# A change to a kernel

A Trainium2 kernel in raw Bass. Each change is traced through the code before it is run; then its result is given, and at the end why.

## The inputs

From the reference program:

~~~python
kernel_name = 'mk_gnn_resnorm_d2_gnn_r8_30dd6c'
~~~

The reference program's inputs, by name, type and shape:

~~~text
x: float32 [6250, 128]
src: int32 [106250]
dst: int32 [106250]
edge_attr_3: float32 [106250, 3]
edge_type_4: int32 [106250]
edge_weight: float32 [106250]
L0_gnn_W_up0: float32 [32, 32]
L0_gnn_W_up1: float32 [32, 32]
L0_gnn_mlp_w0: float32 [8, 64]
L0_gnn_mlp_b0: float32 [64]
L0_gnn_mlp_w1: float32 [64, 64]
L0_gnn_mlp_b1: float32 [64]
L0_gnn_mlp_w2: float32 [64, 128]
L0_gnn_mlp_b2: float32 [128]
L0_gnn_W_out0: float32 [64, 32]
L0_gnn_W_out1: float32 [64, 32]
L1_gnn_W1: float32 [4, 256, 128]
L1_gnn_b1: float32 [4, 128]
L1_gnn_W2: float32 [4, 128, 128]
L1_gnn_b2: float32 [4, 128]
L1_gnn_attn_w: float32 [4, 256]
L1_gnn_attn_b: float32 [4]
L1_gnn_w_ih: float32 [384, 128]
L1_gnn_w_hh: float32 [384, 128]
L1_gnn_b_ih: float32 [384]
L1_gnn_b_hh: float32 [384]
L1_gnn_ln_gamma: float32 [128]
L1_gnn_ln_beta: float32 [128]
~~~

## The kernel

This version passes the check below. Parts that the changes do not touch are left out, as marked.

~~~python
import concourse.bass as bass
from concourse import mybir
from concourse.alu_op_type import AluOpType as ALU
from contextlib import ExitStack
P = 128
N = 6250
E = 106250
H = 128
MUL = 32
NB = 8
T = 4
WIN = 32
TPS = 8
PPS = TPS // 2
SLOTS = 4
STEPS = -(-E // (P * TPS))
TILES = STEPS * TPS
LTILES = TILES + 2 * TPS
NT = -(-N // P)
# ... lines 20 to 22 left out
GRP = 7
NG = NT // GRP
PW = H + 1
HID = 64
ECH = 16
SPC = STEPS // (ECH // 2)
HALF = P * TPS // 2
LN_EPS = 1e-5
OUT_OF_RANGE = 1024.0
UN = 2 * P
# ... lines 33 to 50 left out
class Own:
    def __init__(self, eng, sem):
        self.eng, self.sem, self.n = eng, sem, 0
    def did(self, ins):
        self.n += 1
        ins.then_inc(self.sem, 1)
        return self.n
    def then(self, ins):
        self.eng.wait_ge(self.sem, self.did(ins))
class Mem:
    def __init__(self, nc, ctx):
        self.nc, self.ctx = nc, ctx
    def sb(self, name, shape, dt=f32):
        return self.ctx.enter_context(self.nc.sbuf_tensor(name, shape, dt))
    def ps(self, name, shape, dt=f32):
        return self.ctx.enter_context(self.nc.psum_tensor(name, shape, dt))
    def sem(self, name):
        return self.ctx.enter_context(self.nc.semaphore(name))
    def sems(self, name, n):
        return [self.sem(f"{name}{k}") for k in range(n)]
def build(nc, a, out):
    top = ExitStack()
    with top:
        m = Mem(nc, top)
        k = dict(
# ... lines 76 to 80 left out
            typef=m.sb("typef", [P, LTILES]),
            start=m.sb("start", [1, LTILES // 2], i32),
            n_left=m.sb("n_left", [1, 2], i32),
            zero=m.sb("zero", [P, 512]),
            part=m.sb("part", [P, 1]),
# ... lines 86 to 92 stand in the diff
            key_row=nc.dram_tensor("key_row_d", [STEPS + 2, TPS * P], bf16).ap(),
            x1=nc.dram_tensor("x1_d", [NP, H], f32).ap(),
            x1_t=nc.dram_tensor("x1_t_d", [P, CHUNKS * CH * P], f32).ap(),
            p_tab=nc.dram_tensor("p_tab_d", [NP * T, PW], f32).ap(),
            q_tab=nc.dram_tensor("q_tab_d", [CHUNKS * CH * P * T, PW], f32).ap(),
        )
        later = update_weights(nc, m)
        with ExitStack() as until_edges1:
# ... lines 101 to 109 stand in the diff
        leftover1(nc, a, k, dram, later, out)
def layer0_weights(nc, m):
    return dict(
        w0=m.sb("w0", [2 * NB, P]), b0=m.sb("b0", [P, 1]),
        w1=m.sb("w1", [P, P]), b1=m.sb("b1", [P, 1]),
        w2=m.sb("w2", [P, 2 * P]),
        b2=m.sb("b2", [3, 4 * P], bf16), ones=m.sb("ones", [3, P], bf16),
        y=m.sb("y", [P, TILES, 3]),
        dloc=m.sb("dloc0", [P, LTILES]),
# ... lines 119 to 124 stand in the diff
        att_b=m.sb("att_b", [3, T]), w_p=m.sb("w_p", [P, T, PW]),
    )
def update_weights(nc, m):
    return dict(
        w2=m.sb("w2_1", [P, T, H]), b2=m.sb("b2_1", [P, H]), w_ih=m.sb("w_ih", [P, 3 * H]),
# ... lines 130 to 153 left out
def load_later(e, a, w, v, sem):
# ... lines 155 to 168 left out
    pairs += [(w["b2"][WIN * p:WIN * p + T, :], a["b2"]) for p in range(PPS)]
    for to, source in pairs:
        e.dma_start(to, source).then_inc(sem, 16)
    return len(pairs)
def split3(e, own, src, hi, mid, lo, rest):
    own.then(e.tensor_copy(hi, src))
    own.then(e.tensor_tensor(rest, src, hi, ALU.subtract))
# ... lines 176 to 182 stand in the diff
        cols = SPC * HALF
        at = 2 * NACC0
        emb = acc[:, at:at + cols]
        vec = acc[:, at + cols:at + cols + 3 * TILES].rearrange("p (t c) -> p t c", c=3)
        vec2 = acc[:, at + cols + 3 * TILES:at + cols + 6 * TILES].rearrange("p (t c) -> p t c", c=3)
        spans = [slice(lo * HALF, hi * HALF) for lo, hi in ((0, SPC // 2), (SPC // 2, SPC))]
        src_i, dst_i, type_i = (m.sb(n, [P, LTILES], i32) for n in ("src_i", "dst_i", "type_i"))
        start_i = m.sb("start_i", [P, LTILES // 2], i32)
        dstf, hit = (m.sb(n, [P, LTILES]) for n in ("dstf", "hit"))
# ... lines 192 to 195 left out
        p_idx, q_idx = src_i[:].bitcast(u32), dst_i[:].bitcast(u32)
# ... lines 197 to 204 left out
        key_r = acc[0:rows, 2 * row + PPS:keys].bitcast(bf16)
        ld_row, row_ok, row_st = m.sem("ld_row"), m.sem("row_ok"), m.sem("row_st")
        centre_i, centre = m.sb("centre_i", [P, 1], i32), m.sb("centre", [P, 1])
# ... lines 208 to 210 left out
        XT, BANKS = GRP * P, 3
        def in_order(group, chunk):
            for g in range(SLOTS):
                group(g)
            for s in range(SPC):
                chunk(s)
                if s % 2 and SLOTS + s // 2 < NG:
# ... lines 218 to 225 stand in the diff
            "ld_len", "ld_dst", "ld_type", "ld_src", "ld_start", "ld_wide", "ld_vec", "ld_w", "ld_up", "ld_b2"))
        ld_x = m.sems("ld_x", SLOTS)
        up_clear, w_clear, gate = (m.sem(n) for n in ("up_clear", "w_clear", "gate"))
        v_own, s_own, g_own = (m.sem(n) for n in ("v_own", "s_own", "g_own"))
        len_ok, len_st, exp_ok, norm_ok, root_ok, hits_ok, count_ok, idx_ok = (m.sem(n) for n in (
            "len_ok", "len_st", "exp_ok", "norm_ok", "root_ok", "hits_ok", "count_ok", "idx_ok"))
        emb_st, stored, mm_ok, tab_ok = (m.sem(n) for n in ("emb_st", "stored", "mm_ok", "tab_ok"))
        tab_st = m.sems("tab_st", 2)
        wide_mm, row_clear, centre_ok = (m.sem(n) for n in ("wide_mm", "row_clear", "centre_ok"))
        with nc.Block() as block:
            @block.sync
            def _(e):
# ... lines 238 to 240 left out
                for u in range(SLOTS):
                    e.dma_start(w["idx"][:, u, :], a["src"].bitcast(u32)[:, u * TPS:(u + 1) * TPS])\
                        .then_inc(w["idx_in"][u], 16)
# ... lines 244 to 247 left out
                e.dma_start(emb[0:ECH, :], dram["length"]).then_inc(ld_wide, 16)
                e.wait_ge(w_clear, 3)
                for half in range(2):
                    lo, hi = HID * half, HID * (half + 1)
                    e.dma_start(w["w0"][NB * half:NB * (half + 1), lo:hi], a["mlp_w0"]).then_inc(ld_w, 16)
                    e.dma_start(w["w1"][lo:hi, lo:hi], a["mlp_w1"]).then_inc(ld_w, 16)
                    e.dma_start(w["w2"][lo:hi, P * half:P * (half + 1)], a["mlp_w2"]).then_inc(ld_w, 16)
                    e.dma_start(w["b0"][lo:hi, :], a["mlp_b0"]).then_inc(ld_w, 16)
                    e.dma_start(w["b1"][lo:hi, :], a["mlp_b1"]).then_inc(ld_w, 16)
# ... lines 257 to 264 left out
                for n, span in enumerate(spans):
                    e.wait_ge(exp_ok, n + 1)
                    first, steps = span.start // HALF, (span.stop - span.start) // HALF
                    for g in range(ECH // 2):
                        at_step = SPC * g + first
# ... lines 270 to 281 stand in the diff
            def _(e):
# ... lines 283 to 292 left out
                def node_rows(g):
                    e.wait_ge(mm_ok, g + 1)
                    if g + SLOTS < NG:
# ... lines 296 to 298 left out
                    e.activation(tab[:, g % 2], ps_m[:, g % 2, 0:GRP, :], ACT.Copy, scale=float(MUL) ** -0.5)\
                        .then_inc(tab_ok, 1)
                def square(s):
# ... lines 302 to 308 stand in the diff
                e.activation(norm2[:], norm2[:], ACT.Sqrt).then_inc(root_ok, 1)
# ... lines 310 to 315 stand in the diff
                e.memset(w_up[:], 0.0).then_inc(up_clear, 1)
                own.then(e.iota(centre_i[:], pattern=[[0, 1]], base=0, channel_multiplier=1))
                own.then(e.memset(of_row[:], 1.0))
                own.then(e.affine_select(out=of_row[:], in_=of_row[:], compare_op=ALU.is_ge, fill=0.0, base=0,
                                         pattern=[[1, P]], channel_multiplier=-NB))
                e.affine_select(out=of_row[:], in_=of_row[:], compare_op=ALU.is_ge, fill=0.0, base=NB - 1,
                                pattern=[[-1, P]], channel_multiplier=NB).then_inc(row_clear, 1)
# ... lines 323 to 331 left out
                e.memset(w["w0"][:], 0.0).then_inc(w_clear, 1)
                e.memset(w["w1"][:], 0.0).then_inc(w_clear, 1)
# ... lines 334 to 339 left out
                node0_g = dram["node0"].rearrange("(p t) f -> p t f", p=P)
                for g in range(NG):
                    e.wait_ge(tab_ok, g + 1)
                    e.sem_inc(gate, 1)
                    e.dma_start(node0_g[:, g * GRP:(g + 1) * GRP, :], tab[:, g % 2])\
                        .then_inc(tab_st[g % 2], 16)
# ... lines 346 to 352 stand in the diff
            @block.vector
            def _(e):
# ... lines 355 to 357 left out
                own.then(e.tensor_scalar(beyond, length, 1.0, OUT_OF_RANGE, ALU.is_gt, ALU.mult))
                e.scalar_tensor_tensor(length, length, 0.0, beyond, ALU.max, ALU.add).then_inc(len_ok, 1)
                e.wait_ge(g_own, 8)
                own.then(e.tensor_scalar(centre_i[:], centre_i[:], NB - 1, None, ALU.bitwise_and))
                e.tensor_scalar(centre[:], centre_i[:], -1.0, None, ALU.mult).then_inc(centre_ok, 1)
                own.then(e.tensor_scalar(over_i[:], over_i[:], P - SLOTS, None, ALU.bitwise_and))
                own.then(e.tensor_scalar(over_r[:], over_i[:], float(UN // SLOTS), -2.0 * UN, ALU.mult, ALU.add))
                own.then(e.tensor_scalar(over_r[:], over_r[:], float(LAST), None, ALU.min))
                own.did(e.tensor_scalar(full_r[:], k["part"][:], float(CH * P), float(CH * P - WIN), ALU.mult, ALU.add))
                own.did(e.memset(one[:], 1.0))
                e.memset(w["ones"][:], 1.0)
                e.wait_ge(ld_dst, 16)
                e.wait_ge(ld_start, 16)
                own.did(e.tensor_copy(dstf[:], dst_i[:]))
                own.then(e.tensor_copy(startf[:], start_i[:]))
                pairs = "p (g t) -> p g t"
                of_step = startf[:].rearrange("p (j q) -> p j q", q=PPS)[:, :, 0]
                own.then(e.scalar_tensor_tensor(startf[:], past, float(LAST), startf[:], ALU.min, ALU.max))
                own.then(e.tensor_tensor(startf[:], startf[:], hit[:, 0:LTILES // 2], ALU.min))
                own.did(e.tensor_copy(k["start"][:], startf[0:1, :]))
                own.did(e.tensor_tensor(w["dloc"][:].rearrange(pairs, t=TPS), dstf[:].rearrange(pairs, t=TPS),
# ... lines 379 to 385 left out
                own.did(e.tensor_scalar(w["w0"][:], w["w0"][:], float(NB) ** 0.5, None, ALU.mult))
# ... lines 387 to 389 left out
                for r in range(3):
                    own.then(e.tensor_scalar(b2_of[:, r:r + 1], k["part"][0:3, :], float(r), None, ALU.is_equal))
                own.then(e.tensor_scalar(w["b2"][:], b2_parts[0][:], b2_of[:, 0:1], None, ALU.mult))
# ... lines 393 to 398 stand in the diff
                own.then(e.tensor_scalar(norm2[:], norm2[:], 3.0 ** 0.5, None, ALU.mult))
                own.did(e.tensor_tensor(w["y"][:], vec, spread(norm2[:], 2, 3), ALU.mult))
                e.wait_ge(ld_type, 16)
                own.then(e.tensor_copy(k["typef"][:], type_i[:]))
                e.wait_ge(ld_src, 16)
                own.did(e.scalar_tensor_tensor(p_idx, src_i[:], float(T), k["typef"][:], ALU.mult, ALU.add))
                own.did(e.scalar_tensor_tensor(q_idx, dstf[:], float(T), k["typef"][:], ALU.mult, ALU.add))
                e.sem_inc(idx_ok, 1)
                e.wait_ge(ld_row, 16 * 3)
                own.then(e.tensor_scalar(start_r.bitcast(i32), start_r.bitcast(i32), over_r[0:rows, :], full_r[0:rows, :],
                                         ALU.max, ALU.min))
# ... lines 410 to 412 left out
                e.scalar_tensor_tensor(key_r, dst_r, float(T), type_r.bitcast(i32), ALU.mult, ALU.add)\
                    .then_inc(row_ok, 1)
                own.did(e.scalar_tensor_tensor(k["key"][:], k["typef"][:], float(WIN), k["dloc"][:],
                                               ALU.mult, ALU.add))
# ... lines 417 to 420 left out
                e.sem_inc(hits_ok, 1)
                own.then(e.scalar_tensor_tensor(k["key"][:], k["key"][:], 1.0, hit[:], ALU.add, ALU.mult))
                own.did(e.tensor_scalar(k["key"][:], k["key"][:], 1.0, None, ALU.subtract))
                e.wait_ge(row_st, 16)
# ... lines 425 to 428 left out
            def _(e):
                def node_rows(g):
                    e.wait_ge(ld_x[g % SLOTS], 16 * (g // SLOTS + 1))
                    if g >= 2:
                        e.wait_ge(tab_ok, g - 1)
                    for t in range(GRP):
                        last = e.matmul(ps_m[:, g % 2, t, :], x_t[g % SLOTS][:, t * P:(t + 1) * P], w_up[:],
                                        start=True, stop=True)
                    last.then_inc(mm_ok, 1)
                def widen(s):
                    if s == 0:
                        e.wait_ge(row_clear, 1)
# ... lines 441 to 450 stand in the diff
    return [e.alloc_register(f"{tag}_start{p}") for p in range(PPS)]
# ... lines 452 to 454 left out
def gather_step(e, idx, table, buf, landed, h):
    for t in range(TPS):
        e.indirect_dma_start(
            out=buf[:, h, t, :], out_offset=None, in_=table,
            in_offset=bass.IndirectOffsetOnAxis(ap=idx[:, h, t:t + 1], axis=0),
        ).then_inc(landed[h], 16)
def gather_loop(e, idx, idx_in, table, buf, landed, used, gate, first=0):
    slots = len(landed)
    with e.Fori(first, STEPS // slots) as i:
        for h in range(slots):
            e.wait_ge(idx_in[h], i * 16 + 16)
            e.sem_inc(gate, 1)
            e.wait_ge(used, i * slots + (h + 1))
            e.sem_inc(gate, 1)
# ... lines 469 to 471 left out
def layer0_mlp3(e, w, h2, ps_w):
    for bank in range(2):
        e.matmul(ps_w[:, 4 * bank:4 * bank + 4, :], w["ones"][:], w["b2"][:], start=True, stop=False)
    for t in range(PPS):
        last = e.matmul(ps_w[:, 2 * t:2 * t + 2, :], h2[:, t * P:(t + 1) * P], w["w2"][:], start=False,
                        stop=t % 2 == 1)
    return last
class Messages:
# ... lines 480 to 494 left out
    def w3_product(self, e, wt):
        return e.tensor_tensor(self.cols[1][:, :, 3, :], wt[:, :, 3, :], self.vy[:, :, 0, :], ALU.mult)
    def by_component(self, e, tile, y):
        for c in range(3):
            last = e.activation(self.cols[1][:, tile, c, :], self.ws[:, tile, :], ACT.Copy, scale=y[:, c:c + 1])
# ... lines 500 to 522 stand in the diff
            m.sem(n + "_0") for n in ("o_mm", "x_ld", "x_used", "own_x", "gate_x", "var_ok", "root_ok", "x1_ok",
                                      "t_mm", "t_ok", "p_mm", "p_even", "p_odd"))
        x1_st, xt_st, p_st, pad_st = (m.sem(n + "_0") for n in ("x1_st", "xt_st", "p_st", "pad_st"))
# ... lines 526 to 532 left out
        ends = [ps_h[:], ps_w[:, 0, 4:8, :].rearrange("p t f -> p (t f)"), ps_x[:],
                ps_w[:, 1, 4:8, :].rearrange("p t f -> p (t f)"), ps_w[:, 0, 0:4, :].rearrange("p t f -> p (t f)"),
                ps_w[:, 1, 0:4, :].rearrange("p t f -> p (t f)")]
        with nc.Block() as block:
            @block.sync
            def _(e):
# ... lines 539 to 546 stand in the diff
                    e.sem_inc(gate_x, 1)
                    e.dma_start(v["x_in"], x_g[:, bass.ds(g * UB, UB), :]).then_inc(x_ld, 16)
                def store_tables(g):
                    e.wait_ge(p_even, g * 2 + 2)
                    e.sem_inc(gate_x, 1)
                    e.wait_ge(p_odd, g * 2 + 3)
                    e.sem_inc(gate_x, 1)
                    e.dma_start(p_g[:, bass.ds(g * UB, UB), :], v["p_buf"]).then_inc(p_st, 16)
                def store_x1(g):
                    e.wait_ge(x1_ok, g + 1)
                    e.sem_inc(gate_x, 1)
                    e.dma_start(x1_g[:, bass.ds(g * UB, UB), :], v["x1"]).then_inc(x1_st, 16)
                def store_x1_t(g):
                    e.wait_ge(t_ok, g + 1)
                    e.sem_inc(gate_x, 1)
# ... lines 562 to 569 stand in the diff
                        if before and u == 1:
                            store_tables(i - (LAG + 1))
                        if unit and u == 2:
                            if not last:
                                load_x(i - (LAG - 1))
                            store_x1(i - LAG)
# ... lines 576 to 582 stand in the diff
                for s in (x1_st, xt_st, p_st):
                    e.sem_inc(s, 16)
# ... lines 585 to 597 left out
                for t in range(END):
                    e.wait_ge(p_even, 2 * UNITS + 1 + t)
                    e.wait_ge(p_odd, 2 * UNITS + 2 + t)
# ... lines 601 to 618 stand in the diff
                                                    .rearrange("p t c -> p (t c)"))
                    return last
                CLEAR = (T * NACC - v["end"]) // (LAG * SLOTS)
                assert CLEAR * LAG * SLOTS == T * NACC - v["end"]
                def clear_high(j):
                    e.activation(k["acc"][:, bass.ds(j * CLEAR + v["end"], CLEAR)],
                                 k["zero"][:, 0:1].to_broadcast([P, CLEAR]), ACT.Copy)
                def copy_sums(g, added):
                    e.wait_ge(acc_own, added + 2)
                    e.wait_ge(o_mm, g + 1)
                    e.sem_inc(gate_x, 1)
                    e.activation(v["sums"], acc[:, :, bass.ds(g * UN, UN)], ACT.Copy).then_inc(sums_ok, 1)
                def clear_sums(g):
                    e.wait_ge(sums_ok, g + 1)
                    e.sem_inc(gate_x, 1)
                    e.activation(acc[:, :, bass.ds(g * UN, UN)], k["zero"][:].rearrange("p (b n) -> p b n", b=2),
                                 ACT.Copy)
                def root(value, n):
                    e.preload_act_table(ACT.Sqrt)
                    e.wait_ge(var_ok, value)
                    e.activation(rstd[:, 0:n], rstd[:, 0:n], ACT.Sqrt).then_inc(root_ok, 1)
                def nodes_t(g):
                    e.wait_ge(t_mm, g + 1)
                    e.wait_ge(xt_st, g * 16 + 16)
                    e.activation(v["x1_t"], ps_x[:, 0:UN], ACT.Copy).then_inc(t_ok, 1)
                def table_out(g, t):
# ... lines 645 to 647 left out
                    e.activation(v["p_buf"][:, t, HW:2 * HW], ps_x[:, 0:HW], ACT.Copy).then_inc(p_odd, 1)
                def steps(i, unit, before, last=False):
                    for u in range(SLOTS):
                        j, h = i * SLOTS + u, u % 2
# ... lines 652 to 658 stand in the diff
                        if unit and u == 2:
                            nodes_t(i - LAG)
# ... lines 661 to 667 stand in the diff
                            copy_sums(i - LAG, i * SLOTS)
                        if unit and u == 1:
                            clear_sums(i - LAG)
# ... lines 671 to 679 stand in the diff
                with e.Fori(LAG + 1, LOOPS - 1) as i:
                    steps(i, True, True)
# ... lines 682 to 685 left out
                e.activation(v["x1_te"], ps_w[:, 1, 0:END, :].rearrange("p t f -> p (t f)"), ACT.Copy).then_inc(t_ok, 1)
# ... lines 687 to 689 left out
            @block.tensor
            def _(e):
# ... lines 692 to 703 stand in the diff
                                        stop=t == TPS - 1)
                    return last
# ... lines 706 to 709 left out
                def half_table(to, nodes, b):
                    some = slice(b * HW, (b + 1) * HW)
                    e.matmul(to[:, 0:HW], w["ones"][:], v["bias"][:, some], start=True, stop=False)
                    e.matmul(to[:, 0:HW], nodes, v["w_p"][:, some], start=False, stop=True).then_inc(p_mm, 1)
# ... lines 714 to 724 left out
                def table(g, t, b):
# ... lines 726 to 731 left out
                    half_table(ps_x, v["x1_t"][:, t * P:(t + 1) * P], b)
                def steps(i, unit, before, last=False):
                    for u in range(SLOTS):
                        j, h = i * SLOTS + u, u % 2
                        e.wait_ge(half_ok, j + 1)
                        e.wait_ge(acc_own, j + 1)
# ... lines 738 to 744 stand in the diff
                            nodes_t(i - LAG)
# ... lines 746 to 752 stand in the diff
                        if unit and u == 0:
# ... lines 754 to 756 left out
                        if unit and u == 3:
# ... lines 758 to 771 stand in the diff
                e.sem_inc(o_mm, 1)
# ... lines 773 to 780 left out
                e.wait_ge(acc_own, STEPS + 2)
# ... lines 782 to 794 left out
            def _(e):
# ... lines 796 to 799 left out
                def add(j, h):
                    e.load([reg], k["start"][0:1, bass.ds(j * PPS, 1)])
                    at = acc[:, :, bass.ds(e.snap(reg, min_val=0, max_val=N), P)]
                    e.wait_ge(sum_mm, j + 1)
                    e.wait_ge(acc_own, j + 2)
                    e.tensor_tensor(at, at, ps_a[:, h, 0:2, :], ALU.add).then_inc(acc_own, 1)
                def residual(x1, out, x_in, x_value, done, n):
# ... lines 807 to 815 left out
                    e.sem_inc(gate_x, 1)
# ... lines 817 to 830 left out
                def table_out(g, t):
# ... lines 832 to 834 left out
                    e.tensor_copy(v["p_buf"][:, t, 0:HW], ps_x[:, 0:HW]).then_inc(p_even, 1)
                def weights():
# ... lines 837 to 854 left out
                    own_w.then(e.tensor_scalar(v["bias"], v["parts"][:, 0, :], row_of[:, 0:1], None, ALU.mult))
                    for r in range(1, 3):
                        last = e.scalar_tensor_tensor(v["bias"], v["parts"][:, r, :], row_of[:, r:r + 1], v["bias"],
                                                      ALU.mult, ALU.add)
                        own_w.then(last)
                    e.sem_inc(w_ok, 1)
                def messages(i, u, first=False, unit=False, before=False, last=False):
# ... lines 862 to 864 left out
                    e.wait_ge(landed[u], i * (16 * TPS) + 16 * TPS)
                    mine.vy_product(e, vec, y).then_inc(own, 1)
                    e.wait_ge(w_mm, j + 1)
                    mine.ws_product(e, wt, s).then_inc(ws_ok, 1)
                    mine.w0_product(e, wt, s)
                    mine.w2_product(e, wt, vec).then_inc(half_ok, 1)
                    e.wait_ge(own, j * 3 + 1)
                    mine.dot_sum(e, 1).then_inc(own, 1)
                    e.wait_ge(half_ok, j + 1)
                    e.sem_inc(used, 1)
# ... lines 875 to 879 left out
                    mine.w3_product(e, wt).then_inc(plain_ok, 1)
# ... lines 881 to 890 left out
                e.sem_inc(used, SLOTS)
# ... lines 892 to 914 left out
class Turns:
    def __init__(self, turn, gate):
        self.turn, self.gate = turn, gate
    def length(self, plan):
        return sum(x[0] * self.length(x[1]) if isinstance(x[0], int) else 1 for x in plan)
    def emit(self, e, name, plan, done=0, index=()):
        for x in plan:
# ... lines 922 to 927 left out
            else:
                who, work = x
                if who == name:
                    e.wait_ge(self.turn, done + 1)
                    e.sem_inc(self.gate, 1)
                    work(e, index).then_inc(self.turn, 1)
                done = done + 1
def run_if_left(nc, k, m, layer, plan):
    turns = Turns(m.sem("turn"), m.sem("turn_gate"))
    with nc.Block() as block:
        def part(name):
            def run(e):
                flag = e.alloc_register(f"left{layer}_{name}")
                e.load([flag], k["n_left"][0:1, layer:layer + 1])
                with e.If_ne(flag, 0):
                    if name == "sync":
                        e.sem_inc(turns.turn, 1)
# ... lines 945 to 949 left out
def arrived(e, sem, value, turn_nop):
    e.wait_ge(sem, value)
    e.sem_inc(turn_nop, 1)
    return e.nop()
def gather_all(e, idx, table, buf, sem):
    for t in range(TPS):
        e.indirect_dma_start(out=buf[:, t, :], out_offset=None, in_=table,
                             in_offset=bass.IndirectOffsetOnAxis(ap=idx[:, t:t + 1], axis=0)).then_inc(sem, 16)
def leftover0(nc, a, k, dram, w, v):
    with ExitStack() as ctx:
        m = Mem(nc, ctx)
        idx, emb = m.sb("idx_l", [P, TPS], u32), m.sb("emb_l", [2 * NB, HALF])
        gx, msgs = m.sb("gx_l", [P, TPS, H]), Messages(m, "_l")
        h1, h2 = m.sb("h1_l", [P, HALF]), m.sb("h2_l", [P, HALF])
        hot, at_node = m.sb("hot_l", [P, TPS, P]), m.sb("at_node", [P, TPS])
        ps_h, ps_w, ps_a = m.ps("ps_hl", [P, HALF]), m.ps("ps_wl", [P, TPS, H]), m.ps("ps_al", [P, 2, P])
# ... lines 966 to 968 left out
        ps_p, out_l = m.ps("ps_pl", [P, 2, 512]), m.sem("out_l")
        p_g = dram["p_tab"].rearrange("(t p y) f -> p t (y f)", p=P, y=T)
        in_l, gather_l, nop = m.sem("in_l"), m.sem("gather_l"), m.sem("nop_l")
# ... lines 972 to 974 left out
        def load(e, index):
            j, = index
            e.dma_start(emb[:], dram["emb"][bass.ds(j, 1)].rearrange("s r n -> (s r) n")).then_inc(in_l, 16)
            e.dma_start(idx[:], src_v[:, bass.ds(j * TPS, TPS)]).then_inc(in_l, 16)
# ... lines 979 to 1006 left out
        def silu(e, to, bias):
            e.preload_act_table(ACT.Silu)
            return e.activation(to[:], ps_h[:], ACT.Silu, bias=bias[:])
# ... lines 1010 to 1025 left out
        def store(e, index):
            nodes = bass.ds(index[0] * P, P)
            e.dma_start(dram["x1"][nodes, :], x_row[:]).then_inc(out_l, 16)
            e.dma_start(dram["x1_t"][:, nodes], x1_t[:]).then_inc(out_l, 16)
# ... lines 1030 to 1062 left out
def leftover1(nc, a, k, dram, w, out):
    with ExitStack() as ctx:
        m = Mem(nc, ctx)
        idx, idx_q = m.sb("idx_r", [P, TPS], u32), m.sb("idx_rq", [P, TPS], u32)
# ... lines 1067 to 1073 left out
        in_r, gather_r, out_r, nop = m.sem("in_r"), m.sem("gather_r"), m.sem("out_r"), m.sem("nop_r")
# ... lines 1075 to 1078 left out
        def load(e, index):
            j, = index
            cols = bass.ds(j * TPS, TPS)
            e.dma_start(idx[:], dram["p_idx"][:, cols]).then_inc(in_r, 16)
            e.dma_start(idx_q[:], dram["q_idx"][:, cols]).then_inc(in_r, 16)
# ... lines 1084 to 1118 left out
        def load_nodes(e, index):
            nodes = bass.ds(index[0] * P, P)
            e.dma_start(x_t[:], dram["x1_t"][:, nodes]).then_inc(in_r, 16)
            e.dma_start(x_row[:], dram["x1"][nodes, :]).then_inc(in_r, 16)
            return arrived(e, in_r, index[0] * 32 + (STEPS * 48 + 32), nop)
        def node_sums(e, index):
            nodes = bass.ds(index[0] * P, P)
# ... lines 1126 to 1185 left out
        last = e.tensor_scalar(out[:, t, :], x[:, t, :], mv[:, t, 0:1], rstd[:, t:t + 1],
                               ALU.subtract, ALU.mult)
    return last
def edges1(nc, k, dram, later, nodes, out):
    with ExitStack() as ctx:
# ... lines 1191 to 1193 left out
        idx = m.sb("idx1", [P, SLOTS, TPS], u32)
        gp = m.sb("gp", [P, SLOTS, TPS, PW])
        win = m.sb("win", [P, 2, PPS, PW])
        key_row = m.sb("key_row", [P, 2, TPS * P], bf16)
# ... lines 1198 to 1208 left out
        idx_in, landed = m.sems("idx_in1", SLOTS), m.sems("landed1", SLOTS)
        win_in, row_in = m.sems("win_in", 2), m.sems("row_in", 2)
        (used, gate, hot_ok, hx_ok, e_mm, pre_ok, score_ok, hid_ok, sc_ok, sum_mm, acc_own, score_own, zero_ok) = (
            m.sem(n + "_1") for n in ("used", "gate", "hot_ok", "hx_ok", "e_mm", "pre_ok", "score_ok", "hid_ok",
                                      "sc_ok", "sum_mm", "acc_own", "score_own", "zero_ok"))
        w2, b2, w_ih, w_hh, b_ih, b_hh, gamma, beta = (later[n] for n in (
# ... lines 1215 to 1223 left out
        q_mm, q_ev = m.sem("q_mm"), m.sem("q_ev")
# ... lines 1225 to 1227 left out
        (b_ok, a_mm, a_ok, rz_mm, rz_ok, hi_mm, cand_ok, tanh_ok, new_ok, n_mm, mid_ok, xt_ld, xt_used, xr_ld, xr_used,
         y_ok, y_st, own_f, own_n, var_ok, root_ok, rec_ok, res_ok, gate_v) = (
            m.sem(n + "_v") for n in ("b_ok", "a_mm", "a_ok", "rz_mm", "rz_ok", "hi_mm", "cand_ok", "tanh_ok", "new_ok",
# ... lines 1231 to 1237 left out
        iota_ok = m.sem("iota_ok1")
        minus_half, half_ok = m.sb("minus_half1", [P, 2]), m.sem("half_ok1")
        with nc.Block() as block:
# ... lines 1241 to 1246 left out
            def load_idx(e, j, u):
                e.dma_start(idx[:, u, :], dram["p_idx"][:, bass.ds(j * TPS, TPS)]).then_inc(idx_in[u], 16)
            @block.sync
            def _(e):
# ... lines 1251 to 1264 left out
                for s in q_st:
                    e.sem_inc(s, 16)
# ... lines 1267 to 1290 left out
                def store(g, n):
                    e.wait_ge(y_ok, g + 1)
                    e.dma_start(out_g[:, bass.ds(g * (UN // P), n // P), :], mid[:, 0:n // P, :]).then_inc(y_st, 16)
                for s in (xt_used, xr_used):
                    e.sem_inc(s, 1)
                e.sem_inc(y_st, 16)
# ... lines 1297 to 1310 left out
                for h in range(2):
                    e.wait_ge(win_in[h], 16 * PPS * (STEPS // 2 + 1))
                    e.wait_ge(row_in[h], 16 * (STEPS // 2 + 1))
            @block.gpsimd
            def _(e):
                e.memset(minus_half[:], -0.5).then_inc(half_ok, 1)
                e.wait_ge(half_ok, 1)
# ... lines 1318 to 1323 left out
            def _(e):
# ... lines 1325 to 1342 left out
                def candidate(g, n):
                    e.wait_ge(cand_ok, g + 2)
                    e.activation(cand[:, 0:n], cand[:, 0:n], ACT.Tanh, bias=b_ih[:, 2:3]).then_inc(tanh_ok, 1)
# ... lines 1346 to 1356 left out
                def steps(i, unit, before, last=False, table=False):
                    for u in range(SLOTS):
# ... lines 1359 to 1375 left out
                        if not last:
                            e.wait_ge(landed[u], i * (16 * TPS) + 16 * TPS)
# ... lines 1378 to 1407 left out
            def _(e):
# ... lines 1409 to 1415 left out
                def node_sums(g, n, steps_done):
                    nodes = bass.ds(g * UN, n)
                    e.wait_ge(acc_own, steps_done * PPS + 1)
# ... lines 1419 to 1422 left out
                    e.matmul(ps_u[:, 0, 0:n], b2[:], k["acc_s"][:, nodes], start=False, stop=True).then_inc(a_mm, 1)
# ... lines 1424 to 1448 left out
                def steps(i, unit, before, table=False):
                    for u in range(SLOTS):
# ... lines 1451 to 1478 left out
                        last.then_inc(sum_mm, 1)
# ... lines 1480 to 1518 left out
                                    spread(k["typef"][:, tiles], 2, T), ALU.is_equal)
# ... lines 1520 to 1717 left out
~~~

## The check

Each version is built for the chip and then run in the instruction-level simulator with its race detector on. The run must end, and the outputs must be finite and agree with the reference within bounds. A version can fail by a data race, a semaphore race, a deadlock, NaN or inf, wrong values, a read of memory that it has not written, or a refusal by the build. The simulator fills memory that was never written with NaN and refuses most reads of bytes that still belong to an earlier tile. The race detector takes semaphore waits and drains, with what follows from them, as order. Queue order serves between TensorE's matmuls and transposes, except in the row-tile case below; on another engine it does not order a compute instruction's write after an earlier compute instruction's read, whatever the distance. It also counts as data races, when nothing orders them, two engines on one PSUM bank and 32-partition quadrant, reads included; two matmuls from different row tiles of one tiling mode into one bank and quadrant; and two Pool instructions in which different Q7 cores both read or both write the same 16 partitions, the cores being counted from each operand's start partition. A wait on an engine's compute instruction covers its earlier compute instructions. Most reads of SBUF or PSUM bytes last written under another tensor's name are refused, padding included.

## Change 1, to the kernel above

~~~diff
--- before.py
+++ after.py
@@ -86,7 +86,7 @@
         )
         dram = dict(
             length=nc.dram_tensor("length_d", [ECH, SPC * HALF], f32).ap(),
-            emb=nc.dram_tensor("emb_d", [STEPS, 2 * NB, HALF], f32).ap(),
+            emb=nc.dram_tensor("emb_d", [STEPS + 1, 2 * NB, HALF], f32).ap(),
             node0=nc.dram_tensor("node0_d", [NP, H], f32).ap(),
             p_idx=nc.dram_tensor("p_idx_d", [P, LTILES], u32).ap(),
             q_idx=nc.dram_tensor("q_idx_d", [P, LTILES], u32).ap(),
@@ -101,9 +101,11 @@
             later.update(between_weights(nc, Mem(nc, until_edges1)))
             with ExitStack() as layer0:
                 w = layer0_weights(nc, Mem(nc, layer0))
-                prepare(nc, a, k, dram, dict(w, b2_1=later["b2"]))
                 nodes = node_views(k, later)
-                edges0(nc, a, k, dram, w, later, nodes)
+                with ExitStack() as until_leftover0:
+                    mlp = first_mlp(Mem(nc, until_leftover0))
+                    prepare(nc, a, k, dram, dict(w, b2_1=later["b2"]), mlp)
+                    edges0(nc, a, k, dram, w, later, nodes, mlp)
                 leftover0(nc, a, k, dram, w, nodes)
         k["acc_s"] = m.sb("acc_s", [P, NACC])
         edges1(nc, k, dram, later, nodes, out)
@@ -119,6 +121,22 @@
         idx=m.sb("idx0", [P, SLOTS, TPS], u32), gx=m.sb("gx0", [P, SLOTS, TPS, H]),
         idx_in=m.sems("idx_in", SLOTS), landed=m.sems("landed", SLOTS),
     )
+def first_mlp(m):
+    return dict(
+        h1=m.sb("h1", [P, HALF]), h2=m.sb("h2", [P, HALF]),
+        ps_h=m.ps("ps_h", [P, HALF]), ps_x=m.ps("ps_x", [P, 512]), ps_w=m.ps("ps_w", [P, 2, TPS, H]),
+        h1_mm=m.sem("h1_mm"), h1_ok=m.sem("h1_ok"), h2_mm=m.sem("h2_mm"), h2_ok=m.sem("h2_ok"), w_mm=m.sem("w_mm"),
+    )
+def layer0_silu(e, w, mlp, layer, value):
+    mm, ok = (mlp["h1_mm"], mlp["h1_ok"]) if layer == 1 else (mlp["h2_mm"], mlp["h2_ok"])
+    e.wait_ge(mm, value)
+    e.activation(mlp[f"h{layer}"][:], mlp["ps_h"][:], ACT.Silu, bias=w[f"b{layer - 1}"][:]).then_inc(ok, 1)
+def layer0_second(e, w, mlp, value):
+    e.wait_ge(mlp["h1_ok"], value)
+    e.matmul(mlp["ps_h"][:], w["w1"][:], mlp["h1"][:], start=True, stop=True).then_inc(mlp["h2_mm"], 1)
+def layer0_third(e, w, mlp, h, value):
+    e.wait_ge(mlp["h2_ok"], value)
+    layer0_mlp3(e, w, mlp["h2"], mlp["ps_w"][:, h]).then_inc(mlp["w_mm"], 1)
 def between_weights(nc, m):
     return dict(
         out_a=m.sb("out_a", [P, MUL]), out_b=m.sb("out_b", [P, MUL]), att=m.sb("att", [P, 2, T]),
@@ -176,7 +194,7 @@
     own.then(e.tensor_copy(mid, rest))
     own.then(e.tensor_tensor(rest, rest, mid, ALU.subtract))
     own.then(e.tensor_copy(lo, rest))
-def prepare(nc, a, k, dram, w):
+def prepare(nc, a, k, dram, w, mlp):
     with ExitStack() as ctx:
         m = Mem(nc, ctx)
         acc = k["acc"]
@@ -218,8 +236,9 @@
                     group(SLOTS + s // 2)
         x_t = [w["gx"][:, u].rearrange("p t f -> p (t f)")[:, 0:XT] for u in range(SLOTS)]
         tab = m.sb("tab", [P, 2, GRP, H])
-        ps_m = m.ps("ps_m", [P, 2, 8, P])
-        ps_b = m.ps("ps_b", [P, BANKS, HALF])
+        ps_m = mlp["ps_w"]
+        ps_b = [mlp["ps_h"], mlp["ps_x"], m.ps("ps_b", [P, HALF])]
+        mlp_ok = m.sem("mlp_ok")
         ps_n = m.ps("ps_n", [1, 2])
         of_row = m.sb("of_row", [ECH, P])
         ld_len, ld_dst, ld_type, ld_src, ld_start, ld_wide, ld_vec, ld_w, ld_up, ld_b2 = (m.sem(n) for n in (
@@ -270,12 +289,8 @@
                         e.dma_start(dram["emb"][at_step:at_step + steps].rearrange("s r n -> r s n"),
                                     emb[2 * NB * g:2 * NB * (g + 1), span].rearrange("r (s n) -> r s n", s=steps))\
                             .then_inc(emb_st, 16)
-                e.wait_ge(row_ok, 1)
-                e.dma_start(dram["key_row"], key_r).then_inc(row_st, 16)
-                e.wait_ge(idx_ok, 1)
-                e.dma_start(dram["p_idx"], p_idx).then_inc(stored, 16)
-                e.dma_start(dram["q_idx"], q_idx).then_inc(stored, 16)
-                e.wait_ge(stored, 16 * 2)
+                e.dma_start(dram["emb"][STEPS], k["zero"][0:2 * NB, :]).then_inc(stored, 16)
+                e.wait_ge(stored, 16 * 3)
                 e.wait_ge(emb_st, 16 * ECH)
                 e.wait_ge(ld_w, 16 * 10)
             @block.scalar
@@ -302,7 +317,7 @@
                     if s == 0:
                         e.wait_ge(centre_ok, 1)
                     e.wait_ge(wide_mm, s + 1)
-                    e.activation(emb[:, s * HALF:(s + 1) * HALF], ps_b[:, s % BANKS, :], ACT.Square, bias=centre[:],
+                    e.activation(emb[:, s * HALF:(s + 1) * HALF], ps_b[s % BANKS][:], ACT.Square, bias=centre[:],
                                  scale=float(NB - 1)).then_inc(s_own, 1)
                 in_order(node_rows, square)
                 e.wait_ge(norm_ok, 1)
@@ -310,6 +325,16 @@
                 e.wait_ge(s_own, SPC)
                 for n, span in enumerate(spans):
                     e.activation(emb[:, span], emb[:, span], ACT.Exp, scale=-0.5).then_inc(exp_ok, 1)
+                e.preload_act_table(ACT.Silu)
+                layer0_silu(e, w, mlp, 1, 1)
+                layer0_silu(e, w, mlp, 2, 1)
+                e.wait_ge(idx_ok, 1)
+                e.dma_start(dram["p_idx"], p_idx).then_inc(stored, 16)
+                e.dma_start(dram["q_idx"], q_idx).then_inc(stored, 16)
+                layer0_silu(e, w, mlp, 1, 2)
+                layer0_silu(e, w, mlp, 2, 2)
+                e.wait_ge(row_ok, 1)
+                e.dma_start(dram["key_row"], key_r).then_inc(row_st, 16)
             @block.gpsimd
             def _(e):
                 own = Own(e, g_own)
@@ -346,7 +371,7 @@
                 for h in range(2):
                     e.wait_ge(tab_st[h], 16 * ((NG + 1 - h) // 2))
                     e.sem_inc(gate, 1)
-                for u in range(SLOTS):
+                for u in range(SLOTS - 1):
                     e.wait_ge(w["idx_in"][u], 16)
                     e.sem_inc(gate, 1)
                     gather_step(e, w["idx"], dram["node0"], w["gx"], w["landed"], u)
@@ -393,6 +418,7 @@
                 for r in range(1, 3):
                     own.then(e.scalar_tensor_tensor(w["b2"][:], b2_parts[r][:], b2_of[:, r:r + 1], w["b2"][:],
                                                     ALU.mult, ALU.add))
+                e.sem_inc(mlp_ok, 1)
                 e.wait_ge(root_ok, 1)
                 own.then(e.tensor_scalar(norm2[:], norm2[:], 1e-12, None, ALU.add))
                 own.then(e.reciprocal(norm2[:], norm2[:]))
@@ -441,10 +467,24 @@
                         e.wait_ge(ld_wide, 16)
                     if s >= BANKS:
                         e.wait_ge(s_own, s - BANKS + 1)
-                    e.matmul(ps_b[:, s % BANKS, :], of_row[:], emb[0:ECH, s * HALF:(s + 1) * HALF], start=True,
+                    e.matmul(ps_b[s % BANKS][:], of_row[:], emb[0:ECH, s * HALF:(s + 1) * HALF], start=True,
                              stop=True).then_inc(wide_mm, 1)
                 e.wait_ge(ld_up, 16 * 4)
                 in_order(node_rows, widen)
+                def first(j):
+                    e.matmul(mlp["ps_h"][:], w["w0"][:], emb[0:2 * NB, j * HALF:(j + 1) * HALF], start=True, stop=True)\
+                        .then_inc(mlp["h1_mm"], 1)
+                e.wait_ge(mlp_ok, 1)
+                e.wait_ge(s_own, SPC)
+                e.wait_ge(tab_ok, NG)
+                e.wait_ge(exp_ok, 1)
+                first(0)
+                layer0_second(e, w, mlp, 1)
+                layer0_third(e, w, mlp, 0, 1)
+                first(1)
+                layer0_second(e, w, mlp, 2)
+                e.wait_ge(mlp["h2_ok"], 2)
+                first(2)
                 e.wait_ge(hits_ok, 1)
                 e.matmul(ps_n[:], one[:], n_hit[:], start=True, stop=True).then_inc(count_ok, 1)
 def start_registers(e, tag):
@@ -500,23 +540,21 @@
         return last
     def tile(self, t, b):
         return self.msg[:, b, t * H:(t + 1) * H]
-def edges0(nc, a, k, dram, w, later, v):
+def edges0(nc, a, k, dram, w, later, v, mlp):
     with ExitStack() as ctx:
         m = Mem(nc, ctx)
         idx, gx, idx_in, landed = (w[n] for n in ("idx", "gx", "idx_in", "landed"))
         emb = m.sb("emb0", [2 * NB, 2, HALF])
-        h1, h2 = m.sb("h1", [P, HALF]), m.sb("h2", [P, HALF])
         msgs = [Messages(m, str(h)) for h in range(2)]
         hot = m.sb("hot0", [P, 2, TPS, P])
         stats, mv, rstd = m.sb("stats0", [P, END, 6]), m.sb("mv0", [P, END, 2]), m.sb("rstd0", [P, END])
         row_of = m.sb("row_of", [3, 3])
-        ps_h, ps_x = m.ps("ps_h", [P, HALF]), m.ps("ps_x", [P, 512])
-        ps_w = m.ps("ps_w", [P, 2, TPS, H])
+        ps_h, ps_x, ps_w = (mlp[n] for n in ("ps_h", "ps_x", "ps_w"))
         ps_a = m.ps("ps_a", [P, 2, 4, P])
         emb_in = m.sems("emb_in", 2)
-        used, gate, h1_mm, h1_ok, h2_mm, h2_ok, w_mm, half_ok, plain_ok, ws_ok, y_ok, own, sum_mm, acc_own = (
-            m.sem(n) for n in ("used", "gate0", "h1_mm", "h1_ok", "h2_mm", "h2_ok", "w_mm", "half_ok", "plain_ok",
-                               "ws_ok", "y_ok", "own0", "sum_mm", "acc_own"))
+        h1_mm, h2_ok, w_mm = (mlp[n] for n in ("h1_mm", "h2_ok", "w_mm"))
+        used, gate, half_ok, plain_ok, ws_ok, y_ok, own, sum_mm, acc_own = (
+            m.sem(n) for n in ("used", "gate0", "half_ok", "plain_ok", "ws_ok", "y_ok", "own0", "sum_mm", "acc_own"))
         later_ld, iota_ok, w_ok, w_own, sums_ok = (m.sem(n) for n in ("later_ld", "iota_ok", "w_ok", "w_own0",
                                                                                 "sums_ok0"))
         o_mm, x_ld, x_used, own_x, gate_x, var_ok, root_ok, x1_ok, t_mm, t_ok, p_mm, p_even, p_odd = (
@@ -539,8 +577,8 @@
                 def load_idx(j, u):
                     e.dma_start(idx[:, u, :], src_v[:, bass.ds(j * TPS, TPS)]).then_inc(idx_in[u], 16)
                 def load_emb(j, h):
-                    e.wait_ge(h1_mm, j + 1)
-                    e.dma_start(emb[:, h, :], dram["emb"][bass.ds(j + 2, 1)].rearrange("s r n -> (s r) n"))\
+                    e.wait_ge(h1_mm, j + 4)
+                    e.dma_start(emb[:, h, :], dram["emb"][bass.ds(j + 5, 1)].rearrange("s r n -> (s r) n"))\
                         .then_inc(emb_in[h], 16)
                 def load_x(g):
                     e.wait_ge(x_used, g + 1)
@@ -562,8 +600,8 @@
                     e.dma_start(dram["x1_t"][:, bass.ds(g * UN, UN)], v["x1_t"]).then_inc(xt_st, 16)
                 def steps(i, unit, before, last=False):
                     for u in range(SLOTS):
-                        if not last or u < SLOTS - 2:
-                            load_emb(i * SLOTS + u, u % 2)
+                        if not last:
+                            load_emb(i * SLOTS + u, 1 - u % 2)
                         if not last:
                             e.wait_ge(landed[u], i * (16 * TPS) + 16 * TPS)
                             load_idx(i * SLOTS + (u + SLOTS), u)
@@ -576,7 +614,7 @@
                         if unit and u == 3:
                             store_x1_t(i - LAG)
                 for h in range(2):
-                    e.dma_start(emb[:, h, :], dram["emb"][h]).then_inc(emb_in[h], 16)
+                    e.dma_start(emb[:, 1 - h, :], dram["emb"][h + 3]).then_inc(emb_in[1 - h], 16)
                 assert load_later(e, a, later, v, later_ld) == N_LATER
                 e.dma_start(dram["x1_t"][:, NP:], k["zero"][:, 0:CHUNKS * CH * P - NP]).then_inc(pad_st, 16)
                 e.sem_inc(x_used, 1)
@@ -601,18 +639,18 @@
                     e.dma_start(p_g[:, NT - END + t, :], v["p_buf_e"][:, t, :]).then_inc(pad_st, 16)
                 e.wait_ge(later_ld, 16 * N_LATER)
                 for h in range(2):
-                    e.wait_ge(emb_in[h], 16 * (STEPS // 2))
+                    e.wait_ge(emb_in[h], 16 * (STEPS // 2 - 1))
                 for s in (x1_st, xt_st, p_st):
                     e.wait_ge(s, 16 * (UNITS + 1))
                 e.wait_ge(pad_st, 16 * (4 + END))
             @block.gpsimd
             def _(e):
+                e.wait_ge(idx_in[SLOTS - 1], 16)
+                e.sem_inc(gate, 1)
+                gather_step(e, idx, dram["node0"], gx, landed, SLOTS - 1)
                 gather_loop(e, idx, idx_in, dram["node0"], gx, landed, used, gate, first=1)
             @block.scalar
             def _(e):
-                def silu(out, bias, mm, ok, value):
-                    e.wait_ge(mm, value)
-                    e.activation(out[:], ps_h[:], ACT.Silu, bias=bias[:]).then_inc(ok, 1)
                 def components(j, h, tiles):
                     for t in tiles:
                         last = msgs[h].by_component(e, t, w["y"][:, bass.ds(j * TPS + t, 1), :]
@@ -652,7 +690,7 @@
                         e.wait_ge(ws_ok, j + 1)
                         components(j, h, range(0, TPS // 2))
                         if not last or u < SLOTS - 2:
-                            silu(h1, w["b0"], h1_mm, h1_ok, j + 3)
+                            layer0_silu(e, w, mlp, 1, j + 3)
                         components(j, h, range(TPS // 2, TPS)).then_inc(y_ok, 1)
                         if before and u == 0:
                             table_out(i - (LAG + 1), 1)
@@ -661,7 +699,7 @@
                         if unit and u == 3:
                             table_out(i - LAG, 0)
                         if not last or u < SLOTS - 2:
-                            silu(h2, w["b1"], h2_mm, h2_ok, j + 3)
+                            layer0_silu(e, w, mlp, 2, j + 3)
                         if not unit:
                             clear_high(j)
                         if unit and u == 0:
@@ -671,9 +709,6 @@
                             root(i - (LAG - 1), UB)
                             e.preload_act_table(ACT.Silu)
                 e.preload_act_table(ACT.Silu)
-                for n in range(2):
-                    silu(h1, w["b0"], h1_mm, h1_ok, n + 1)
-                    silu(h2, w["b1"], h2_mm, h2_ok, n + 1)
                 with e.Fori(0, LAG) as i:
                     steps(i, False, False)
                 steps(LAG, True, False)
@@ -692,12 +727,6 @@
                 def first(h, emb_value):
                     e.wait_ge(emb_in[h], emb_value)
                     e.matmul(ps_h[:], w["w0"][:], emb[:, h, :], start=True, stop=True).then_inc(h1_mm, 1)
-                def second(value):
-                    e.wait_ge(h1_ok, value)
-                    e.matmul(ps_h[:], w["w1"][:], h1[:], start=True, stop=True).then_inc(h2_mm, 1)
-                def third(h, value):
-                    e.wait_ge(h2_ok, value)
-                    layer0_mlp3(e, w, h2, ps_w[:, h]).then_inc(w_mm, 1)
                 def sums(h, b):
                     for t in range(TPS):
                         last = e.matmul(ps_a[:, h, b, :], msgs[h].tile(t, b), hot[:, h, t, :], start=t == 0,
@@ -738,7 +767,7 @@
                         sums(h, 0)
                         e.wait_ge(plain_ok, j + 1)
                         if not last or u < SLOTS - 1:
-                            third(1 - h, j + 2)
+                            layer0_third(e, w, mlp, 1 - h, j + 2)
                         if before and u == 0:
                             table(i - (LAG + 1), 1, 1)
                         if unit and u == 2:
@@ -746,7 +775,7 @@
                         if unit and u == 3:
                             table(i - LAG, 0, 1)
                         if not last or u < SLOTS - 2:
-                            second(j + 3)
+                            layer0_second(e, w, mlp, j + 3)
                         e.wait_ge(plain_ok, j + 2)
                         e.wait_ge(y_ok, j + 1)
                         sums(h, 1).then_inc(sum_mm, 1)
@@ -758,14 +787,7 @@
                             table(i - LAG, 1, 0)
                         if not last or u < SLOTS - 3:
                             e.wait_ge(h2_ok, j + 3)
-                            first(1 - h, i * (16 * SLOTS // 2) + 16 * ((u + 3) // 2 + 1))
-                first(0, 16)
-                second(1)
-                third(0, 1)
-                first(1, 16)
-                second(2)
-                e.wait_ge(h2_ok, 2)
-                first(0, 32)
+                            first(1 - h, i * (16 * SLOTS // 2) + 16 * (u // 2 + 1))
                 e.sem_inc(acc_own, 2)
                 e.sem_inc(plain_ok, 1)
                 e.sem_inc(p_odd, 1)
~~~

### Trace

1. Hunks in order.
 - DRAM `emb` gains row 104.
 - `build` opens `until_leftover0`, which makes `mlp` and passes it to `prepare` and `edges0`.
 - `first_mlp` and the `layer0_*` helpers own h1, h2, ps_h, ps_x, ps_w and five semaphores.
 - In `prepare`, ps_m becomes ps_w, ps_b becomes [ps_h, ps_x, own bank], and `mlp_ok` is new.
 - Sync drops the key_row/p_idx/q_idx stores and adds a zero-row store, with `stored` now awaited at 48.
 - Scalar's square indexes the list; scalar gains four silus and the three stores.
 - GpSimd gathers slots 0–2 only.
 - Vector increments `mlp_ok`.
 - Tensor gains three first-layer, two second-layer and one third-layer products.
 - `edges0` takes its buffers from mlp; emb loads are shifted to step j+5 with the slot flipped; the slot-3 gather and the silu/second/third calls move; the warm-up is removed.

2. Constants: STEPS = 104, SPC = 13, NG = 7, so a full loop has 26 trips of 4 slots.

3. PSUM during `prepare`: ps_h 1 bank, ps_x 1, ps_w [P,2,8,128] fp32 4, ps_b 1, ps_n 1, which is 8. During `edges0`: 6 from mlp plus ps_a 2, again 8. Both fit. SBUF holds h1 and h2 (2 KiB each) earlier; the total cannot be formed from the printed lines.

4. Could a warm-up product overwrite a PSUM bank still being read? `first(0)` writes ps_h, which was ps_b[0]; squares 0, 3, 6, 9, 12 read it, and `e.wait_ge(s_own, SPC)` precedes. `layer0_third(..., 0, 1)` writes ps_w[:, 0], which node groups used; `e.wait_ge(tab_ok, NG)` covers all seven copies. `first(1)` follows the wait h2_ok ≥ 1, and `first(2)` follows h2_ok ≥ 2, so the silu reads of ps_h are finished.

5. Are the operands ready? `emb[0:2 * NB, j * HALF:...]` for j = 0, 1, 2 is columns 0–1535 of partitions 0–15. The stores map group g = 0 to steps 0–12, so these are steps 0, 1, 2. Span 0 is six steps, covered by `exp_ok` 1. The weights: `mlp_ok` comes right after an `own.then`, whose wait covers the earlier vector instructions, including `ones`. The vector's wait on ld_w is in left-out lines.

6. Emb rotation in `edges0`. Initial loads put step 3 in slot 1 and step 4 in slot 0. At j = 0, `load_emb` waits h1_mm ≥ 4 (steps 0–3 multiplied) and puts step 5 in slot 1. PE: u = 0 takes slot 1 at 16, u = 1 slot 0 at 16, u = 2 slot 1 at 32, u = 3 slot 0 at 32. Trip i = 1, u = 0 is step 7, slot 1, at 48: loads 3, 5, 7 make 48. In the last trip, i = 25, u = 0 is step 103, slot 1, at 816: 51 loads of 16. The last load, j = 99, fetches row 104, the added row, into slot 0. The final wait `16 * (STEPS // 2 - 1)` is 816 on each slot. All counts agree.

7. MLP counts across the blocks: `prepare` leaves h1_mm 3, h2_ok 2 and w_mm 1. The loop at j = 0 uses third at h2_ok ≥ 2 into ps_w[:, 1], silu 1 at h1_mm ≥ 3 and second at h1_ok ≥ 3. They continue correctly, under the same tensor names.

8. The gather of slot 3: `e.wait_ge(idx_in[SLOTS - 1], 16)` precedes it. The next idx load for that slot waits landed[3] ≥ 128, which needs all eight gathers. No other increment can meet the wait.

9. The zero-row store: k["zero"][0:16, :] is [16, 512], matching emb[104]. Its writer is in left-out lines. Sync has waited on w_clear and both exp_ok values by then, but whether these cover the writer is not visible.

10. Deadlock? Scalar's first silu needs `mlp_ok`, incremented on vector before its root_ok wait; scalar raised root_ok earlier anyway. Vector's later `row_st` wait needs scalar's key_row store, which needs silus fed by PE, which no longer needs vector after `mlp_ok`. `idx_ok` and `row_ok` both precede that vector wait. No cycle appears in the printed lines.

11. The moved stores. Removed from sync: `e.wait_ge(row_ok, 1)` before key_row, then `e.wait_ge(idx_ok, 1)` before p_idx and q_idx. On scalar the order is reversed: `idx_ok` and the p_idx/q_idx stores come first, `row_ok` last. Does `idx_ok` alone prove that p_idx and q_idx are written? Vector runs `own.did(e.scalar_tensor_tensor(p_idx, ...))`, `own.did(e.scalar_tensor_tensor(q_idx, ...))`, `e.sem_inc(idx_ok, 1)`. These are adjacent. `did` attaches an increment of v_own but does not wait; only `then` does. So `idx_ok` is raised by a separate semaphore instruction behind two vector writes that may be in flight. The Trainium skill's PSUM page states that a trailing sequencer instruction waits only for dispatch of earlier ones, so its increment is no completion signal.

12. Does another edge cover it? Scalar's preceding waits are h1_mm ≥ 1 and h2_mm ≥ 1. They come from PE, whose latest vector evidence is `mlp_ok`, raised before the index arithmetic. The old order was safe since `row_ok` is attached by `.then_inc(row_ok, 1)` to a later vector instruction, and a wait on it covers the earlier two. Now nothing on scalar waits on v_own or row_ok before `e.dma_start(dram["p_idx"], p_idx)`. The DMA reads src_i and dst_i unordered with vector's writes there.

13. key_row itself still follows `row_ok`. `stored` receives exactly 3 × 16, and sync awaits 48. Those close.

14. Weighing: the counts, the PSUM reuse and the emb rotation hold. The missing order in step 12 lies on every schedule for a detector that follows semaphores, even where timing happens to let the writes land first, and it is met within `prepare`. The left-out zero writer is only an unknown. The forecast is a data race between vector's p_idx/q_idx writes and scalar's DMA reads of them. The remaining doubt is whether `sem_inc` on a compute engine is modelled as following completion.

Verdict before the run: it fails with a data race (chance of passing: 24 in 100).

### Result

The version failed with a data race.

~~~text
RaceCondition: Single-core race (core 0)
READ(src_i) without proper synchronization with prior op WRITE(src_i) which is DVE instruction #38, but this READ is only synchronized with DVE instructions through #37. The current op is SDMA packets on HWDGE queue of Activation (qActDynamicHW) engines 0,1,2,3,4,5,6,7,8,9,10,11,12,13,14,15 (#11 on engine 0).
Prior Instruction I-394 : DVE TensorScalarPtr wait:S[ld_src]>=16 out=[dt.uint32@src_i_set:[[848, 128], [1, 848]]] in=[dt.int32@src_i_set:[[848, 128], [1, 848]], 4, dt.float32@typef_set:[[848, 128], [1, 848]]] op0=AluOpType.mult reverse0=False op1=AluOpType.add reverse1=False apply_transpose=False is_tensor_scalar_addr=False is_scalar_tensor_tensor=True is_tensor_tensor_scan=False negate_second_output=False  update:S[v_own]++1
Current Instruction I-177 : ACT DMACopy wait:S[idx_ok]>=1 out=[dt.uint32@p_idx_d_set:[[848, 128], [1, 848]]] in=[dt.uint32@src_i_set:[[848, 128], [1, 848]]] queue=qActDynamicHW mode=Copy oob_is_err=True cce_op=AluOpType.bypass single_packet=False ant_dge_precooked=True  update:S[stored]+=16
~~~

## Trying a fix

Steps 11 and 12 found it: DVE instruction #38, I-394, writes `p_idx` through `src_i`, and ACT's I-177 waits only for `idx_ok`. The repair makes `idx_ok` follow completion: a wait on the `q_idx` write also covers `p_idx`, mending both stores while the moved order stays.

~~~diff
--- before.py
+++ after.py
@@ -429,5 +429,5 @@
                 e.wait_ge(ld_src, 16)
                 own.did(e.scalar_tensor_tensor(p_idx, src_i[:], float(T), k["typef"][:], ALU.mult, ALU.add))
-                own.did(e.scalar_tensor_tensor(q_idx, dstf[:], float(T), k["typef"][:], ALU.mult, ALU.add))
+                own.then(e.scalar_tensor_tensor(q_idx, dstf[:], float(T), k["typef"][:], ALU.mult, ALU.add))
                 e.sem_inc(idx_ok, 1)
                 e.wait_ge(ld_row, 16 * 3)
~~~

`own.then` adds the same single `v_own` increment as `own.did`, so no count moves. Vector now raises `idx_ok` only after both index writes have completed, and scalar's two DMAs inherit that order. The wait depends on vector alone, so it adds no cycle. The remaining risk is a fault the race hid, above all in the warm-up's reuse of `ps_w` and `emb` or the unseen writer of `k["zero"]`; the printed counts make success more likely. Chance of passing: 79 in 100.

The patched version passed the check.

The run confirms that the reported race is gone and that no further fault stops the check; the patched version was not run on a chip. The patch cures the fault: vector collects both index writes before raising `idx_ok`, and scalar keeps the moved stores. It gives up only vector's freedom to run ahead of the `q_idx` write. `mlp_ok` already follows an `own.then`; the lines before `e.sem_inc(hits_ok, 1)` are left out.

## Why change 1 failed

The deciding rule is in the Trainium skill's PSUM page: a sequencer increment waits only for dispatch of the instructions before it. Before the change, sync's `e.wait_ge(row_ok, 1)` stood in front of the index stores; `row_ok` is attached to a later vector instruction, so it covered both writes. After it, scalar's index stores wait for `idx_ok` without `row_ok`, so a chip could store raw `src_i` values as table indices; this was not run. `dst_i` had the same gap.

The trace in hindsight. Steps 11 and 12 decided it and hold. The clause of step 10 that PE no longer needs vector after `mlp_ok` holds for the products that feed the silus, but not for all of PE's work: PE's `e.wait_ge(hits_ok, 1)` comes after them, and vector raises `hits_ok` before its `row_st` wait, so no cycle follows. The result settles the doubt of step 14: the checker does not treat the separate `sem_inc` as completion of the vector write. The weight wait in step 5 and the writer of `k["zero"]` in step 9 rested on left-out lines, and the space sum of step 3 was left open; the patched version ran to the end with all of these unchanged.

To carry over. When a reader's waits are moved, reordered or dropped, check whether the semaphores it still waits on follow the producer's completion: a separate `sem_inc` behind uncollected `did` writes may have been safe only through another wait, on a later instruction of the producer.
